# A change to a kernel

A Trainium2 kernel in Tile for eight cores. Each change is traced through the code before it is run; then its result is given, and at the end why.

## The inputs

From the reference program:

~~~python
kernel_name = 'mk_conv_seq_d2_conv_nchw512_r4_6c5825'
~~~

The reference program's inputs, by name, type and shape, before any split over the cores:

~~~text
x: bfloat16 [32, 128, 32, 32]
L0_conv_gn_w: bfloat16 [128]
L0_conv_gn_b: bfloat16 [128]
L0_conv_qkv_w: bfloat16 [384, 128]
L0_conv_qkv_b: bfloat16 [384]
L0_conv_proj_w: bfloat16 [128, 128]
L0_conv_proj_b: bfloat16 [128]
L1_conv_Wq: bfloat16 [16, 128]
L1_conv_bq: bfloat16 [16]
L1_conv_Wk: bfloat16 [16, 128]
L1_conv_bk: bfloat16 [16]
L1_conv_Wv: bfloat16 [128, 128]
L1_conv_bv: bfloat16 [128]
L1_conv_gamma: bfloat16 [1]
~~~

## The kernel

This version passes the check below.

~~~python
from concourse import mybir
import concourse.bass as bass
from concourse.masks import make_identity
BF = mybir.dt.bfloat16
F32 = mybir.dt.float32
FR = mybir.dt.float32r
ACTF = mybir.ActivationFunctionType
OP = mybir.AluOpType
AX = mybir.AxisListType
NB = 4
N = 1024
C = 128
HN = 512
SCALE = float(C) ** -0.5
def input_shard_spec():
    return {"x": (("core_a", "core_b", "hbm"), None, None, None)}
def col(ap):
    return ap.unsqueeze(1)
def merge(*gens):
    state = [[g, n, 0] for g, n in gens]
    while state:
        state.sort(key=lambda s: (s[2] + 1) / s[1])
        s = state[0]
        try:
            next(s[0])
            s[2] += 1
        except StopIteration:
            state.remove(s)
def kernel(tc, ins, outs):
    nc = tc.nc
    ins = {k: v[tuple(slice(None) for _ in v.shape)] for k, v in ins.items()}
    out = outs[0][:, :, :, :]
    x_in = ins["x"].rearrange("b c h w -> c b (h w)")
    out_v = out.rearrange("(r b) c h w -> b c r (h w)", r=8)
    from contextlib import ExitStack
    with ExitStack() as es:
        cst = es.enter_context(tc.sbuf_pool(name="cst", bufs=1))
        wk = es.enter_context(tc.sbuf_pool(name="wk", bufs=2))
        pp = es.enter_context(tc.sbuf_pool(name="pp", bufs=3))
        big = es.enter_context(tc.psum_pool(name="big", bufs=3))
        sml = es.enter_context(tc.psum_pool(name="sml", bufs=2))
        xs = []
        for b in range(NB):
            t = cst.tile([C, N], BF, name=f"x{b}")
            xs.append(t)
        nc.sync.dma_start(out=xs[0][:], in_=x_in[:, 0, :])
        w3 = cst.tile([C, 3, C], BF, name="w3")
        nc.scalar.dma_start(out=w3[:], in_=ins["L0_conv_qkv_w"].rearrange("(t p) c -> p t c", p=C))
        pw = cst.tile([C, C], BF, name="pw")
        nc.sync.dma_start(out=pw[:], in_=ins["L0_conv_proj_w"])
        vecs = cst.tile([C, 8], BF, name="vecs")
        nc.scalar.dma_start(out=vecs[:, 0:1], in_=col(ins["L0_conv_gn_w"]))
        nc.scalar.dma_start(out=vecs[:, 1:2], in_=col(ins["L0_conv_gn_b"]))
        nc.scalar.dma_start(out=vecs[:, 2:5], in_=ins["L0_conv_qkv_b"].rearrange("(t p) -> p t", p=C))
        nc.gpsimd.dma_start(out=vecs[:, 5:6], in_=col(ins["L0_conv_proj_b"]))
        nc.gpsimd.dma_start(out=vecs[:, 6:7], in_=col(ins["L1_conv_bv"]))
        nc.gpsimd.dma_start(out=vecs[:, 7:8], in_=ins["L1_conv_gamma"].unsqueeze(1).to_broadcast([C, 1]))
        wqk = cst.tile([16, 2, C], BF, name="wqk")
        nc.sync.dma_start(out=wqk[:, 0, :], in_=ins["L1_conv_Wq"])
        nc.sync.dma_start(out=wqk[:, 1, :], in_=ins["L1_conv_Wk"])
        wv1 = cst.tile([C, C], BF, name="wv1")
        nc.sync.dma_start(out=wv1[:], in_=ins["L1_conv_Wv"])
        for b in range(1, NB):
            nc.sync.dma_start(out=xs[b][:], in_=x_in[:, b, :])
        bqk = cst.tile([C, 2], BF, name="bqk")
        nc.gpsimd.memset(bqk[:], 0.0)
        for i, nm in enumerate(("L1_conv_bq", "L1_conv_bk")):
            for j in range(4):
                nc.gpsimd.dma_start(out=bqk[32 * j + 1:32 * j + 17, i:i + 1], in_=col(ins[nm]))
        ident = cst.tile([C, C], BF, name="ident")
        make_identity(nc, ident[:])
        g4 = cst.tile([C, 32, 4], F32, name="g4")
        nc.gpsimd.memset(g4[:], 0.25)
        nc.gpsimd.affine_select(out=g4[:], in_=g4[:], compare_op=OP.is_ge, fill=0.0, base=0,
                                pattern=[[-4, 32], [0, 4]], channel_multiplier=1)
        nc.gpsimd.affine_select(out=g4[:], in_=g4[:], compare_op=OP.is_ge, fill=0.0, base=3,
                                pattern=[[4, 32], [0, 4]], channel_multiplier=-1)
        sel = cst.tile([C, 4, 32], BF, name="sel")
        nc.gpsimd.memset(sel[:], 0.0)
        nc.gpsimd.memset(sel[:, :, 0:1], 1.0)
        vf = cst.tile([C, 8], F32, name="vf")
        nc.vector.tensor_copy(vf[:], vecs[:])
        bqkf = cst.tile([C, 2], F32, name="bqkf")
        nc.vector.tensor_copy(bqkf[:], bqk[:])
        for j in range(4):
            nc.vector.memset(bqkf[32 * j:32 * j + 1, 1:2], 1.0)
        mhalf = cst.tile([C, NB], F32, name="mhalf")
        nc.gpsimd.memset(mhalf[:], -0.5)
        hs = [None] * NB
        def gnorm(lo, hi):
            k = hi - lo
            ms = wk.tile([C, NB, 2], F32, name="ms")
            for b in range(lo, hi):
                st = wk.tile([C, 2, 6], F32, name="st")
                for i in range(2):
                    nc.vector.bn_stats(st[:, i, :], xs[b][:, i * HN:(i + 1) * HN])
                nc.vector.bn_aggr(ms[:, b - lo, :], st[:])
            sq = wk.tile([C, NB], F32, name="sq")
            nc.vector.tensor_mul(sq[:, :k], ms[:, :k, 0], ms[:, :k, 0])
            nc.vector.tensor_add(ms[:, :k, 1], ms[:, :k, 1], sq[:, :k])
            gp = sml.tile([C, 512], F32, name="sm")
            nc.tensor.matmul(gp[:, 0:2 * k], g4[:].rearrange("p a b -> p (a b)"),
                             ms[:, :k, :].rearrange("p a b -> p (a b)"), start=True, stop=True)
            gm = wk.tile([C, NB, 2], F32, name="gm")
            nc.vector.tensor_copy(gm[:, :k, :], gp[:, 0:2 * k].rearrange("p (a b) -> p a b", b=2))
            ve = wk.tile([C, NB], F32, name="ve")
            nc.vector.tensor_mul(sq[:, :k], gm[:, :k, 0], gm[:, :k, 0])
            nc.vector.scalar_tensor_tensor(ve[:, :k], gm[:, :k, 1], 1e-5, sq[:, :k], OP.add, OP.subtract)
            rs = wk.tile([C, NB], F32, name="rs")
            nc.gpsimd.tensor_tensor(rs[:, :k], ve[:, :k], mhalf[:, :k], OP.pow)
            aa = wk.tile([C, NB], F32, name="aa")
            bb = wk.tile([C, NB], F32, name="bb")
            nc.vector.tensor_scalar(aa[:, :k], rs[:, :k], vf[:, 0:1], None, OP.mult)
            nc.vector.tensor_mul(bb[:, :k], gm[:, :k, 0], aa[:, :k])
            nc.vector.tensor_scalar(bb[:, :k], bb[:, :k], -1.0, vf[:, 1:2], OP.mult, OP.add)
            for b in range(lo, hi):
                h = cst.tile([C, N], BF, name=f"h{b}")
                nc.vector.tensor_scalar(h[:], xs[b][:], aa[:, b - lo:b - lo + 1], bb[:, b - lo:b - lo + 1], OP.mult, OP.add)
                hs[b] = h
        gnorm(0, 1)
        p0 = sml.tile([C, 512], F32, name="sm")
        nc.tensor.matmul(p0[:, 0:128], w3[:, 0, :], w3[:, 1, :], start=True, stop=True)
        nc.tensor.matmul(p0[:, 128:129], w3[:, 1, :], vecs[:, 2:3], start=True, stop=True)
        a0 = cst.tile([C, C], BF, name="a0")
        nc.vector.tensor_scalar(a0[:], p0[:, 0:128], SCALE, None, OP.mult)
        u0 = cst.tile([C, 1], F32, name="u0")
        nc.vector.tensor_scalar(u0[:], p0[:, 128:129], SCALE, None, OP.mult)
        pT = sml.tile([C, 512], BF, name="sm")
        nc.tensor.transpose(pT[:, 0:128], pw[:], ident[:])
        nc.tensor.transpose(pT[:, 128:256], wv1[:], ident[:])
        nc.tensor.transpose(pT[:, 256:272], wqk[:, 0, :], ident[0:16, 0:16])
        nc.tensor.transpose(pT[:, 272:288], wqk[:, 1, :], ident[0:16, 0:16])
        pwT = cst.tile([C, C], BF, name="pwT")
        nc.vector.tensor_copy(pwT[:], pT[:, 0:128])
        wv1T = cst.tile([C, C], FR, name="wv1T")
        nc.vector.tensor_scalar(wv1T[:], pT[:, 128:256], vf[:, 7:8], None, OP.mult)
        wq4 = cst.tile([C, 4, 32], FR, name="wq4")
        wk4 = cst.tile([C, 4, 32], FR, name="wk4")
        zer = cst.tile([C, C], F32, name="zer")
        nc.gpsimd.memset(zer[:], 0.0)
        for w4, o in ((wq4, 256), (wk4, 272)):
            nc.vector.tensor_copy(w4[:].rearrange("p a b -> p (a b)"), zer[:])
            nc.vector.tensor_copy(w4[:, :, 1:17], pT[:, o:o + 16].unsqueeze(1).to_broadcast([C, 4, 16]))
        p1 = sml.tile([C, 512], F32, name="sm")
        nc.tensor.matmul(p1[:, 0:128], w3[:, 2, :], pwT[:], start=True, stop=True)
        nc.tensor.matmul(p1[:, 128:129], pwT[:], vecs[:, 4:5], start=True, stop=True)
        w2 = cst.tile([C, C], BF, name="w2")
        nc.vector.tensor_copy(w2[:], p1[:, 0:128])
        pbv = cst.tile([C, 1], F32, name="pbv")
        nc.vector.tensor_add(pbv[:], p1[:, 128:129], vf[:, 5:6])
        gbv = cst.tile([C, 1], F32, name="gbv")
        nc.vector.tensor_mul(gbv[:], vf[:, 6:7], vf[:, 7:8])
        vts = [cst.tile([C, 8, C + 1], BF, name=f"vt{i}") for i in range(4)]
        for t in vts:
            nc.gpsimd.memset(t[:, :, C:C + 1], 1.0)
        x1s = [None] * NB
        q4s = [None] * NB
        k4s = [None] * NB
        negs = [None] * NB
        fins = [cst.tile([C, N], BF, name=f"fin{b}") for b in range(NB)]
        evr = cst.tile([C, NB, 8, N], BF, name="every")
        lsum = cst.tile([C, NB, 8], F32, name="lsum")
        def values(lhs, rhs, vt):
            for g in range(2):
                pv = sml.tile([C, 4, C], F32, name="sm")
                for i in range(4):
                    m = g * 4 + i
                    nc.tensor.matmul(pv[:, i, :], lhs[:, m * C:(m + 1) * C], rhs[:], start=True, stop=True)
                nc.vector.tensor_copy(vt[:, g * 4:(g + 1) * 4, 0:C], pv[:])
                yield
        def attend(lhsf, rhsf, vt, resid, bias, dst, lsl):
            for hh in range(2):
                ps = []
                for p in range(4):
                    sp = big.tile([C, 2, HN], F32, name="bg")
                    for i in range(2):
                        m = 2 * p + i
                        nc.tensor.matmul(sp[:, i, :], lhsf(m), rhsf(m, hh), start=True, stop=True)
                    pt = pp.tile([C, 2, HN], BF, name=f"P{p}")
                    nc.scalar.activation(pt[:], sp[:], ACTF.Exp)
                    ps.append(pt)
                    yield
                tr = sml.tile([C, 4, C], BF, name="sm")
                o = wk.tile([C, 4, C], BF, name="o")
                for j2 in range(2):
                    av = sml.tile([C, 2, C + 1], F32, name="sm")
                    for jj in range(2):
                        j = 2 * j2 + jj
                        for m in range(8):
                            nc.tensor.matmul(av[:, jj, :], ps[m // 2][:, m % 2, j * C:(j + 1) * C], vt[:, m, :],
                                             start=m == 0, stop=m == 7)
                    rl = wk.tile([C, 2], F32, name="rl")
                    nc.vector.reciprocal(rl[:], av[:, :, C])
                    nc.vector.tensor_tensor(o[:, 2 * j2:2 * j2 + 2, :], av[:, :, 0:C],
                                            rl[:].unsqueeze(2).to_broadcast([C, 2, C]), OP.mult)
                    if lsl is not None:
                        nc.vector.tensor_copy(lsl[:, hh * 4 + 2 * j2:hh * 4 + 2 * j2 + 2], av[:, :, C])
                    yield
                for j in range(4):
                    nc.tensor.transpose(tr[:, j, :], o[:, j, :], ident[:])
                nc.vector.scalar_tensor_tensor(dst[:, hh * HN:(hh + 1) * HN], resid[:, hh * HN:(hh + 1) * HN], bias[:],
                                               tr[:].rearrange("p a b -> p (a b)"), OP.add, OP.add)
                yield
        def layer0(b):
            h = hs[b]
            t = wk.tile([C, N], BF, name="t")
            for hh in range(2):
                pt = sml.tile([C, HN], F32, name="sm")
                nc.tensor.matmul(pt[:], a0[:], h[:, hh * HN:(hh + 1) * HN], start=True, stop=True)
                nc.scalar.activation(t[:, hh * HN:(hh + 1) * HN], pt[:], ACTF.Identity, bias=u0[:])
            yield
            vt = vts[b % 2]
            yield from values(h, w2, vt)
            x1 = wk.tile([C, N], FR, name="x1", bufs=3)
            x1s[b] = x1
            yield from attend(lambda m: h[:, m * C:(m + 1) * C], lambda m, hh: t[:, hh * HN:(hh + 1) * HN],
                              vt, xs[b], pbv, x1, lsum[:, b, :])
        def rowmax(b):
            x1 = x1s[b]
            vt = vts[2 + b % 2]
            q4 = wk.tile([C, N], FR, name="q4")
            k4 = wk.tile([C, N], FR, name="k4")
            for hh in range(2):
                for w4, dst, i in ((wq4, q4, 0), (wk4, k4, 1)):
                    pq = sml.tile([C, HN], F32, name="sm")
                    nc.tensor.matmul(pq[:], w4[:].rearrange("p a b -> p (a b)"), x1[:, hh * HN:(hh + 1) * HN],
                                     start=True, stop=True)
                    nc.scalar.activation(dst[:, hh * HN:(hh + 1) * HN], pq[:], ACTF.Identity, bias=bqkf[:, i:i + 1])
                yield
            nm = wk.tile([C, 8], F32, name="nm")
            q4b = wk.tile([C, N], FR, name="q4b")
            dg = wk.tile([C, 8, C], BF, name="dg")
            for j in range(8):
                sp = big.tile([C, 2, HN], F32, name="bg")
                for i in range(2):
                    g = 32 * (2 * (j % 2) + i)
                    nc.tensor.matmul(sp[:, i, :], q4[g:g + 32, j * C:(j + 1) * C], k4[g:g + 32, i * HN:(i + 1) * HN],
                                     start=True, stop=True)
                nc.vector.tensor_reduce(nm[:, j:j + 1], sp[:], AX.XY, OP.max, negate=True)
                nc.vector.tensor_scalar(dg[:, j, :], ident[:], nm[:, j:j + 1], None, OP.mult)
                if j % 4 == 3:
                    hh = j // 4
                    pr = sml.tile([C, HN], F32, name="sm")
                    nc.tensor.matmul(pr[:], sel[:].rearrange("p a b -> p (a b)"),
                                     dg[:, hh * 4:hh * 4 + 4, :].rearrange("p a b -> p (a b)"), start=True, stop=True)
                    sl = slice(hh * HN, (hh + 1) * HN)
                    nc.vector.tensor_tensor(q4b[:, sl], q4[:, sl].bitcast(F32), pr[:], OP.add)
                yield
            yield from values(x1, wv1T, vt)
            q4s[b], k4s[b] = q4b, k4
        def layer1(b):
            q4b, k4 = q4s[b], k4s[b]
            def lf(m):
                g = 32 * (m % 4)
                return k4[g:g + 32, m * C:(m + 1) * C]
            def rf(m, hh):
                g = 32 * (m % 4)
                return q4b[g:g + 32, hh * HN:(hh + 1) * HN]
            yield from attend(lf, rf, vts[2 + b % 2], x1s[b][:].bitcast(F32), gbv, fins[b], None)
            with tc.collective(replica_groups=[list(range(8))], shared_outs=[evr[:, b, :, :]], sems=1) as cc:
                (recv,) = cc.sems
                inc = cc.remote_dma_broadcast_einops(evr[:, b, :, :], fins[b][:], remote_sem=recv, repeat="R p f -> S p R f")
                cc.wait_inc(recv, inc, acquire=[evr[:, b, :, :]])
            nc.sync.dma_start(out=out_v[b], in_=evr[:, b, :, :])
            yield
        U0, UM, U1 = 17, 12, 15
        merge((layer0(0), U0))
        gnorm(1, NB)
        merge((layer0(1), U0), (rowmax(0), UM))
        merge((layer0(2), U0), (rowmax(1), UM), (layer1(0), U1))
        merge((layer0(3), U0), (rowmax(2), UM), (layer1(1), U1))
        merge((rowmax(3), UM), (layer1(2), U1))
        merge((layer1(3), U1))
~~~

## The check

Each version is built for the chip and then run in the instruction-level simulator with its race detector on. The run must end, and the outputs must be finite and agree with the reference within bounds. A version can fail by a data race, a semaphore race, a deadlock, NaN or inf, wrong values, a read of memory that it has not written, or a refusal by the build. The simulator fills memory that was never written with NaN and refuses most reads of bytes that still belong to an earlier tile. Tile gives a tile its slot at its first write; tiles of one tag take their slots in the order in which the code first writes them, while other ready work may be reordered; a deadlock over slots is found when the kernel is built.

## Change 1, to the kernel above

~~~diff
--- before.py
+++ after.py
@@ -36,9 +36,10 @@
     with ExitStack() as es:
         cst = es.enter_context(tc.sbuf_pool(name="cst", bufs=1))
         wk = es.enter_context(tc.sbuf_pool(name="wk", bufs=2))
-        pp = es.enter_context(tc.sbuf_pool(name="pp", bufs=3))
+        pp = es.enter_context(tc.sbuf_pool(name="pp", bufs=2))
         big = es.enter_context(tc.psum_pool(name="big", bufs=3))
-        sml = es.enter_context(tc.psum_pool(name="sml", bufs=2))
+        mxp = es.enter_context(tc.psum_pool(name="mxp", bufs=1))
+        sml = es.enter_context(tc.psum_pool(name="sml", bufs=3))
         xs = []
         for b in range(NB):
             t = cst.tile([C, N], BF, name=f"x{b}")
@@ -115,7 +116,7 @@
             nc.vector.tensor_scalar(bb[:, :k], bb[:, :k], -1.0, vf[:, 1:2], OP.mult, OP.add)
             for b in range(lo, hi):
                 h = cst.tile([C, N], BF, name=f"h{b}")
-                nc.vector.tensor_scalar(h[:], xs[b][:], aa[:, b - lo:b - lo + 1], bb[:, b - lo:b - lo + 1], OP.mult, OP.add)
+                (nc.vector if b == 0 else nc.gpsimd).tensor_scalar(h[:], xs[b][:], aa[:, b - lo:b - lo + 1], bb[:, b - lo:b - lo + 1], OP.mult, OP.add)
                 hs[b] = h
         gnorm(0, 1)
         p0 = sml.tile([C, 512], F32, name="sm")
@@ -150,124 +151,216 @@
         nc.vector.tensor_add(pbv[:], p1[:, 128:129], vf[:, 5:6])
         gbv = cst.tile([C, 1], F32, name="gbv")
         nc.vector.tensor_mul(gbv[:], vf[:, 6:7], vf[:, 7:8])
-        vts = [cst.tile([C, 8, C + 1], BF, name=f"vt{i}") for i in range(4)]
+        vts = [cst.tile([C, 8, C + 1], BF, name=f"vt{i}") for i in range(8)]
         for t in vts:
             nc.gpsimd.memset(t[:, :, C:C + 1], 1.0)
         x1s = [None] * NB
-        q4s = [None] * NB
-        k4s = [None] * NB
-        negs = [None] * NB
         fins = [cst.tile([C, N], BF, name=f"fin{b}") for b in range(NB)]
-        evr = cst.tile([C, NB, 8, N], BF, name="every")
-        lsum = cst.tile([C, NB, 8], F32, name="lsum")
-        def values(lhs, rhs, vt):
-            for g in range(2):
-                pv = sml.tile([C, 4, C], F32, name="sm")
-                for i in range(4):
-                    m = g * 4 + i
-                    nc.tensor.matmul(pv[:, i, :], lhs[:, m * C:(m + 1) * C], rhs[:], start=True, stop=True)
-                nc.vector.tensor_copy(vt[:, g * 4:(g + 1) * 4, 0:C], pv[:])
-                yield
-        def attend(lhsf, rhsf, vt, resid, bias, dst, lsl):
-            for hh in range(2):
-                ps = []
-                for p in range(4):
-                    sp = big.tile([C, 2, HN], F32, name="bg")
-                    for i in range(2):
-                        m = 2 * p + i
-                        nc.tensor.matmul(sp[:, i, :], lhsf(m), rhsf(m, hh), start=True, stop=True)
-                    pt = pp.tile([C, 2, HN], BF, name=f"P{p}")
-                    nc.scalar.activation(pt[:], sp[:], ACTF.Exp)
-                    ps.append(pt)
-                    yield
+        rls = cst.tile([C, 2, NB, 8], F32, name="rls")
+        wq4f = wq4[:].rearrange("p a b -> p (a b)")
+        wk4f = wk4[:].rearrange("p a b -> p (a b)")
+        self_ = sel[:].rearrange("p a b -> p (a b)")
+        def values(lhs, rhs, vt, g, eng):
+            pv = sml.tile([C, 4, C], F32, name="sm")
+            for i in range(4):
+                m = g * 4 + i
+                nc.tensor.matmul(pv[:, i, :], lhs[:, m * C:(m + 1) * C], rhs[:], start=True, stop=True)
+            if eng is nc.scalar:
+                nc.scalar.copy(vt[:, g * 4:(g + 1) * 4, 0:C], pv[:])
+            else:
+                eng.tensor_copy(vt[:, g * 4:(g + 1) * 4, 0:C], pv[:])
+        class Attend:
+            def __init__(self, tag, b, lhsf, rhsf, vt, resid, bias, dst, rl):
+                self.tag, self.b, self.lhsf, self.rhsf, self.vt = tag, b, lhsf, rhsf, vt
+                self.resid, self.bias, self.dst, self.rl = resid, bias, dst, rl
+                self.ps = {}
+                self.o = {}
+            def scores(self, k):
+                hh, p = divmod(k, 4)
+                pt = pp.tile([C, 2, HN], BF, name=f"P{self.tag}{p}")
+                sps = []
+                for i in range(2):
+                    m = 2 * p + i
+                    sp = big.tile([C, HN], F32, name="bg")
+                    nc.tensor.matmul(sp[:], self.lhsf(m), self.rhsf(m, hh), start=True, stop=True)
+                    sps.append(sp)
+                for i in range(2):
+                    nc.scalar.activation(pt[:, i, :], sps[i][:], ACTF.Exp)
+                self.ps[hh, p] = pt
+            def av(self, q, part):
+                hh, j2 = divmod(q, 2)
+                if part == 0:
+                    self.avt = sml.tile([C, 2, C + 1], F32, name="sm")
+                j = 2 * j2 + part
+                for m in range(8):
+                    nc.tensor.matmul(self.avt[:, part, :], self.ps[hh, m // 2][:, m % 2, j * C:(j + 1) * C],
+                                     self.vt[:, m, :], start=m == 0, stop=m == 7)
+                if part == 1:
+                    if j2 == 0:
+                        self.o[hh] = wk.tile([C, 4, C], BF, name=f"o{self.tag}")
+                    rl = self.rl[:, 2 * q:2 * q + 2]
+                    nc.vector.reciprocal(rl, self.avt[:, :, C])
+                    nc.vector.tensor_tensor(self.o[hh][:, 2 * j2:2 * j2 + 2, :], self.avt[:, :, 0:C],
+                                            rl.unsqueeze(2).to_broadcast([C, 2, C]), OP.mult)
+            def back(self, hh):
                 tr = sml.tile([C, 4, C], BF, name="sm")
-                o = wk.tile([C, 4, C], BF, name="o")
-                for j2 in range(2):
-                    av = sml.tile([C, 2, C + 1], F32, name="sm")
-                    for jj in range(2):
-                        j = 2 * j2 + jj
-                        for m in range(8):
-                            nc.tensor.matmul(av[:, jj, :], ps[m // 2][:, m % 2, j * C:(j + 1) * C], vt[:, m, :],
-                                             start=m == 0, stop=m == 7)
-                    rl = wk.tile([C, 2], F32, name="rl")
-                    nc.vector.reciprocal(rl[:], av[:, :, C])
-                    nc.vector.tensor_tensor(o[:, 2 * j2:2 * j2 + 2, :], av[:, :, 0:C],
-                                            rl[:].unsqueeze(2).to_broadcast([C, 2, C]), OP.mult)
-                    if lsl is not None:
-                        nc.vector.tensor_copy(lsl[:, hh * 4 + 2 * j2:hh * 4 + 2 * j2 + 2], av[:, :, C])
-                    yield
                 for j in range(4):
-                    nc.tensor.transpose(tr[:, j, :], o[:, j, :], ident[:])
-                nc.vector.scalar_tensor_tensor(dst[:, hh * HN:(hh + 1) * HN], resid[:, hh * HN:(hh + 1) * HN], bias[:],
+                    nc.tensor.transpose(tr[:, j, :], self.o[hh][:, j, :], ident[:])
+                sl = slice(hh * HN, (hh + 1) * HN)
+                nc.vector.scalar_tensor_tensor(self.dst[:, sl], self.resid[:, sl], self.bias[:],
                                                tr[:].rearrange("p a b -> p (a b)"), OP.add, OP.add)
-                yield
-        def layer0(b):
-            h = hs[b]
-            t = wk.tile([C, N], BF, name="t")
-            for hh in range(2):
-                pt = sml.tile([C, HN], F32, name="sm")
-                nc.tensor.matmul(pt[:], a0[:], h[:, hh * HN:(hh + 1) * HN], start=True, stop=True)
-                nc.scalar.activation(t[:, hh * HN:(hh + 1) * HN], pt[:], ACTF.Identity, bias=u0[:])
-            yield
-            vt = vts[b % 2]
-            yield from values(h, w2, vt)
-            x1 = wk.tile([C, N], FR, name="x1", bufs=3)
-            x1s[b] = x1
-            yield from attend(lambda m: h[:, m * C:(m + 1) * C], lambda m, hh: t[:, hh * HN:(hh + 1) * HN],
-                              vt, xs[b], pbv, x1, lsum[:, b, :])
-        def rowmax(b):
-            x1 = x1s[b]
-            vt = vts[2 + b % 2]
-            q4 = wk.tile([C, N], FR, name="q4")
-            k4 = wk.tile([C, N], FR, name="k4")
-            for hh in range(2):
-                for w4, dst, i in ((wq4, q4, 0), (wk4, k4, 1)):
+        class Max:
+            def __init__(self, b):
+                self.b, self.x1, self.vt = b, x1s[b], vts[4 + b]
+                self.q4 = wk.tile([C, N], FR, name="q4", bufs=3)
+                self.k4 = wk.tile([C, N], FR, name="k4", bufs=4)
+                self.nm = wk.tile([C, 8], F32, name="nm")
+                self.q4b = wk.tile([C, N], FR, name="q4b", bufs=3)
+                self.dg = wk.tile([C, 8, C], BF, name="dg")
+            def qk(self, hh):
+                sl = slice(hh * HN, (hh + 1) * HN)
+                for w4, dst, i in ((wk4f, self.k4, 1), (wq4f, self.q4, 0)):
                     pq = sml.tile([C, HN], F32, name="sm")
-                    nc.tensor.matmul(pq[:], w4[:].rearrange("p a b -> p (a b)"), x1[:, hh * HN:(hh + 1) * HN],
-                                     start=True, stop=True)
-                    nc.scalar.activation(dst[:, hh * HN:(hh + 1) * HN], pq[:], ACTF.Identity, bias=bqkf[:, i:i + 1])
-                yield
-            nm = wk.tile([C, 8], F32, name="nm")
-            q4b = wk.tile([C, N], FR, name="q4b")
-            dg = wk.tile([C, 8, C], BF, name="dg")
-            for j in range(8):
-                sp = big.tile([C, 2, HN], F32, name="bg")
+                    nc.tensor.matmul(pq[:], w4, self.x1[:, sl], start=True, stop=True)
+                    nc.scalar.activation(dst[:, sl], pq[:], ACTF.Identity, bias=bqkf[:, i:i + 1])
+            def smax(self, j):
+                sp = mxp.tile([C, 2, HN], F32, name="mx")
                 for i in range(2):
                     g = 32 * (2 * (j % 2) + i)
-                    nc.tensor.matmul(sp[:, i, :], q4[g:g + 32, j * C:(j + 1) * C], k4[g:g + 32, i * HN:(i + 1) * HN],
-                                     start=True, stop=True)
-                nc.vector.tensor_reduce(nm[:, j:j + 1], sp[:], AX.XY, OP.max, negate=True)
-                nc.vector.tensor_scalar(dg[:, j, :], ident[:], nm[:, j:j + 1], None, OP.mult)
-                if j % 4 == 3:
-                    hh = j // 4
-                    pr = sml.tile([C, HN], F32, name="sm")
-                    nc.tensor.matmul(pr[:], sel[:].rearrange("p a b -> p (a b)"),
-                                     dg[:, hh * 4:hh * 4 + 4, :].rearrange("p a b -> p (a b)"), start=True, stop=True)
-                    sl = slice(hh * HN, (hh + 1) * HN)
-                    nc.vector.tensor_tensor(q4b[:, sl], q4[:, sl].bitcast(F32), pr[:], OP.add)
-                yield
-            yield from values(x1, wv1T, vt)
-            q4s[b], k4s[b] = q4b, k4
-        def layer1(b):
-            q4b, k4 = q4s[b], k4s[b]
-            def lf(m):
+                    nc.tensor.matmul(sp[:, i, :], self.q4[g:g + 32, j * C:(j + 1) * C],
+                                     self.k4[g:g + 32, i * HN:(i + 1) * HN], start=True, stop=True)
+                nc.vector.tensor_reduce(self.nm[:, j:j + 1], sp[:], AX.XY, OP.max, negate=True)
+                nc.gpsimd.tensor_scalar(self.dg[:, j, :], ident[:], self.nm[:, j:j + 1], None, OP.mult)
+            def sel(self, hh):
+                pr = sml.tile([C, HN], F32, name="sm")
+                nc.tensor.matmul(pr[:], self_, self.dg[:, hh * 4:hh * 4 + 4, :].rearrange("p a b -> p (a b)"),
+                                 start=True, stop=True)
+                sl = slice(hh * HN, (hh + 1) * HN)
+                nc.vector.tensor_tensor(self.q4b[:, sl], self.q4[:, sl].bitcast(F32), pr[:], OP.add)
+            def lf(self, m):
                 g = 32 * (m % 4)
-                return k4[g:g + 32, m * C:(m + 1) * C]
-            def rf(m, hh):
+                return self.k4[g:g + 32, m * C:(m + 1) * C]
+            def rf(self, m, hh):
                 g = 32 * (m % 4)
-                return q4b[g:g + 32, hh * HN:(hh + 1) * HN]
-            yield from attend(lf, rf, vts[2 + b % 2], x1s[b][:].bitcast(F32), gbv, fins[b], None)
-            with tc.collective(replica_groups=[list(range(8))], shared_outs=[evr[:, b, :, :]], sems=1) as cc:
+                return self.q4b[g:g + 32, hh * HN:(hh + 1) * HN]
+        def make_t(b, hh, t):
+            pt = sml.tile([C, HN], F32, name="sm")
+            nc.tensor.matmul(pt[:], a0[:], hs[b][:, hh * HN:(hh + 1) * HN], start=True, stop=True)
+            nc.scalar.activation(t[:, hh * HN:(hh + 1) * HN], pt[:], ACTF.Identity, bias=u0[:])
+        def send(b):
+            evr = wk.tile([C, 8, N], BF, name="every")
+            with tc.collective(replica_groups=[list(range(8))], shared_outs=[evr[:]], sems=1) as cc:
                 (recv,) = cc.sems
-                inc = cc.remote_dma_broadcast_einops(evr[:, b, :, :], fins[b][:], remote_sem=recv, repeat="R p f -> S p R f")
-                cc.wait_inc(recv, inc, acquire=[evr[:, b, :, :]])
-            nc.sync.dma_start(out=out_v[b], in_=evr[:, b, :, :])
-            yield
-        U0, UM, U1 = 17, 12, 15
-        merge((layer0(0), U0))
-        gnorm(1, NB)
-        merge((layer0(1), U0), (rowmax(0), UM))
-        merge((layer0(2), U0), (rowmax(1), UM), (layer1(0), U1))
-        merge((layer0(3), U0), (rowmax(2), UM), (layer1(1), U1))
-        merge((rowmax(3), UM), (layer1(2), U1))
-        merge((layer1(3), U1))
+                inc = cc.remote_dma_broadcast_einops(evr[:], fins[b][:], remote_sem=recv, repeat="R p f -> S p R f")
+                cc.wait_inc(recv, inc, acquire=[evr[:]])
+            nc.sync.dma_start(out=out_v[b], in_=evr[:])
+        done = {}
+        step = [0]
+        def ready(u, lag=1):
+            return u in done and done[u] + lag <= step[0]
+        att0, att1, mx = {}, {}, {}
+        def prep(b):
+            t = wk.tile([C, N], BF, name="t")
+            x1s[b] = wk.tile([C, N], FR, name="x1", bufs=4)
+            h = hs[b]
+            att0[b] = Attend("a", b, lambda m: h[:, m * C:(m + 1) * C], lambda m, hh: t[:, hh * HN:(hh + 1) * HN],
+                             vts[b], xs[b], pbv, x1s[b], rls[:, 0, b, :])
+            return t
+        ts = {0: prep(0)}
+        with tc.manual_schedule(engines={mybir.EngineType.PE, mybir.EngineType.Activation, mybir.EngineType.DVE}):
+            for hh in range(2):
+                make_t(0, hh, ts[0])
+                done["T", 0, hh] = -5
+            for g in range(2):
+                values(hs[0], w2, vts[0], g, nc.vector)
+                done["V", 0, g] = -5
+            gn_done = False
+            kl, ke = 0, 0
+            avq, todo = [], []
+            for b in range(NB):
+                if b:
+                    todo += [("T", b, 0), ("T", b, 1), ("V", b, 0), ("V", b, 1)]
+            def can(u):
+                k, b, i = u
+                if k in ("T", "V"):
+                    return kl >= 8 * (b - 1) + 4 and gn_done
+                if k == "B0":
+                    return ready(("A0", b, 2 * i + 1))
+                if k == "B1":
+                    return ready(("A1", b, 2 * i + 1))
+                if k == "QK":
+                    return ready(("B0", b, i))
+                if k == "W":
+                    return ready(("B0", b, i))
+                if k == "SM":
+                    return ready(("QK", b, 1)) and (i == 0 or ("SM", b, i - 1) in done)
+                if k == "SEL":
+                    return ready(("SM", b, 4 * i + 3))
+            def run(u):
+                k, b, i = u
+                done[u] = step[0]
+                if k == "T":
+                    if i == 0:
+                        ts[b] = prep(b)
+                    make_t(b, i, ts[b])
+                elif k == "V":
+                    values(hs[b], w2, vts[b], i, nc.vector)
+                elif k == "B0":
+                    att0[b].back(i)
+                elif k == "B1":
+                    att1[b].back(i)
+                    if i == 1:
+                        send(b)
+                elif k == "QK":
+                    if i == 0:
+                        mx[b] = Max(b)
+                    mx[b].qk(i)
+                elif k == "W":
+                    values(x1s[b], wv1T, vts[4 + b], i, nc.vector)
+                elif k == "SEL":
+                    mx[b].sel(i)
+            todo += [(k, b, i) for b in range(NB) for k in ("B0", "QK", "W", "SEL", "B1") for i in range(2)]
+            sms = [("SM", b, i) for b in range(NB) for i in range(8)]
+            while todo or avq or kl < 8 * NB or ke < 8 * NB:
+                if kl < 8 * NB and ready(("T", kl // 8, 1), 0):
+                    b = kl // 8
+                    att0[b].scores(kl % 8)
+                    kl += 1
+                    if kl % 4 == 0:
+                        hh = (kl // 4 + 1) % 2
+                        avq += [(step[0], "A0", b, 2 * hh), (step[0], "A0", b, 2 * hh + 1)]
+                if not gn_done and kl >= 2:
+                    gnorm(1, NB)
+                    gn_done = True
+                avs = []
+                if avq and avq[0][0] < step[0]:
+                    avs.append(avq.pop(0)[1:])
+                def av(u, part):
+                    (att0 if u[0] == "A0" else att1)[u[1]].av(u[2], part)
+                for u in avs:
+                    av(u, 0)
+                if sms and can(sms[0]):
+                    u = sms.pop(0)
+                    mx[u[1]].smax(u[2])
+                    done[u] = step[0]
+                if ke < 8 * NB and ready(("SEL", ke // 8, (ke % 8) // 4)):
+                    b = ke // 8
+                    if ke % 8 == 0:
+                        att1[b] = Attend("b", b, mx[b].lf, mx[b].rf, vts[4 + b], x1s[b][:].bitcast(F32), gbv,
+                                         fins[b], rls[:, 1, b, :])
+                    att1[b].scores(ke % 8)
+                    ke += 1
+                    if ke % 4 == 0:
+                        hh = (ke // 4 + 1) % 2
+                        avq += [(step[0], "A1", b, 2 * hh), (step[0], "A1", b, 2 * hh + 1)]
+                for u in avs:
+                    av(u, 1)
+                    done[u] = step[0]
+                n = 0
+                for u in list(todo):
+                    if n < 3 and can(u):
+                        run(u)
+                        todo.remove(u)
+                        n += 1
+                step[0] += 1
+                assert step[0] < 1000
~~~

### Trace

1. Hunks in order.
 - Pools: `pp` 3→2, new `mxp` (PSUM, 1 buffer), `sml` 2→3. `big` stays at 3, but its tiles shrink to `[C, HN]`.
 - `gnorm`: h1..h3 move to GpSimd.
 - `vts` grows 4→8; `rls` replaces `lsum` and `rl`; `evr` moves to `wk` with two slots.
 - Generators become `Attend`, `Max`, `send`. New tags are `Pa0..3`, `Pb0..3`, `oa`, `ob`, `mx`, `every`; `q4` has 3 buffers, `k4` 4, `q4b` 3, `x1` 4.
 - `merge` gives way to a step loop under `tc.manual_schedule` for PE, Activation and DVE.

2. Space. PSUM: `big` is 3 × 2 KiB, `mx` is 1 × 4 KiB and `sm` is 3 × 2 KiB. That is 3 + 2 + 3 = 8 banks, exactly full. SBUF per partition: `every` shrinks from 64 to 32 KiB, the P tags take 8 × 2 × 2 = 32, `vts` about 16.5, `q4`+`k4`+`q4b`+`x1` 12+16+12+16 = 56, and `xs`, `h`, `fins` 24. With `t`, `dg`, `o` and the constants the total is near 180 KiB, well under about 208.

3. Slot cycles. With three engines in written order, a cycle needs a tile whose last access is written in or after the instruction that first writes its slot's successor. `Pa0` of half n is written at step s and its successor, two halves on, no earlier than s+8. The half's two av entries join `avq` at s+3. One entry is served per step. Each stream adds at most two per four steps. Let a busy period start at t0 and the entries arrive d steps later. Each stream has then added at most 2·(floor(d/4)+1), so service ends by t0 + 4·floor(d/4) + 4, at most four steps after arrival. The last read is in step s+7 or before. `Pb` has the same bound. Two buffers suffice, even when both streams finish a half in the same step.

4. `sm` slots. Does anything take an `sm` slot while `avt` is half filled? Between `av(u, 0)` and `av(u, 1)` lie only `smax` (tag `mx`) and `scores` (tag `bg`). Every other `sm` tile is filled and drained inside one call, `qk` doing so twice. `avt` has 2 × 129 × 4 = 1032 bytes, inside one bank. Its second group's `start` clears the bank's bits, but the first group has finished all eight matmuls, so its data stays.

5. `mx` with one buffer. `smax(j+1)` on PE must follow the `tensor_reduce` of j, which is written earlier on DVE. It is a stall, with no cycle. Row tiles: j=0 puts g=0 in bank 0 and g=32 in bank 1; j=1 puts g=64 and g=96 in the same banks only after release. In layer 1, consecutive row groups write separate `bg` tiles, which are separate banks. The Trainium skill's PSUM page says that different row tiles cannot access the same PSUM bank at the same time; both uses satisfy it.

6. Loop, first trips. Step 0: `done["T", 0, 1] = -5`, so `scores(0)` runs. Step 1: `kl` = 2, so `gnorm(1, NB)` sets hs[1..3] before any T. Step 3: `kl` = 4 appends A0 (0,0) and (0,1), since `(4 // 4 + 1) % 2` = 0. T(1,0), T(1,1), V(1,0) run; V(1,1) runs in step 4. Steps 4 and 5 serve the avs; B0(0,0) follows the lag, in step 6. Step 7: `kl` = 8 gives hh = 1. Its avs run in steps 8 and 9, then B0(0,1) in 10, QK(0,1) in 11, and SM(0,0) from 12.

7. Are values written before they are read? For b=1, `vts[1]` is filled in steps 3 and 4, and its first av is after `kl` = 12. For `vts[4 + b]`, W depends only on B0 and precedes SEL in `todo` for the same b. Even with `n < 3`, an eligible W is taken before SEL, and `att1` scores require SEL. `values` with g=i reads x1 columns of half i, covered by `("B0", b, i)`. `smax` needs all of `k4`, covered by `ready(("QK", b, 1))`. `q4b` half hh is covered by `(ke % 8) // 4`. The `rls` slices are written by `reciprocal` just before their read.

8. `wk` rotations. `t` of b takes the slot of b−2: T(b) needs `kl >= 8 * (b - 1) + 4`, past the last scores of b−2 at `kl` = 8(b−1). `q4` of 3 takes slot 0: QK(3,0) needs `kl` ≥ 28, while SEL(0,1) falls near step 20. `q4b` of 3 takes slot 0: SEL(3,0) is no earlier than about step 40, while `att1[0]` scores run from about 17 to 25. `dg` of b+2 comes at least eight SM steps after the last SM of b, and SEL of lower b stands early in `todo`. `oa` and `ob` are reused two halves later, after `back` has been taken. `x1` and `k4` are never reused.

9. GpSimd work. `tensor_scalar` for h and `dg` uses only SBUF operands (`xs`, `aa`, `bb`, `ident`, `nm`), so its lack of PSUM access is respected. Does DVE wait in a circle on it? `rs` by `pow` depends on earlier DVE output only. `dg` depends on the preceding reduce, and PE consumes it in a later step. No wait runs backwards.

10. `every` with two slots. `send(2)` lands peers' rows in the bytes of `send(0)`, which this core's output DMA may still read. Does anything hold a faster peer? The broadcast sits in `tc.collective(... shared_outs=[evr[:]], sems=1)`, whose peers wait for ready signals. The slot release depends on the sync DMA that reads it, and the declared output is the whole tile. All cores run the same order, so addresses agree. The body of the collective is not printed; the declared buffer is what carries this ordering. `fins[b]` stays distinct per b, and B1(b,0) precedes B1(b,1) in `todo`, so both halves are written before the send.

11. Ending and names. `todo` empties as each predicate becomes true; the last unit is B1(3,1), well short of 1000 steps. `self_` is formed outside class `Max`, so its method `sel` hides no tile that is needed. `prep` binds its own `h` and `t`, so the lambdas do not drift with b.

12. Weighing. Step 3 removes the tightest slot risk with one step to spare, and no read precedes its writer. The riskiest new access is the peer write into a reused `every` slot; `shared_outs=[evr[:]]` closes it through the ready handshake. What remains is an unseen detail of the collective or of the manual schedule. The forecast is that the version passes.

Verdict before the run: it passes the check (chance of passing: 83 in 100).

### Result

The version passed the check.

## Why change 1 passed

A near version deadlocked:

~~~text
concourse.bass_interp.DeadlockException: Deadlock detected!
Tile k4_951 (needed by I-957, InstActivation from kernel.py::226) is waiting for a slot of tag 'k4' (without tag= or offset=, a tile's tag is its name) of pool 'wk' (bufs=2); all of that tag's slots are held by k4_419, k4_629.
Tile bg_991 (needed by I-992, InstMatmult from kernel.py::186) is waiting for a slot of tag 'bg' (without tag= or offset=, a tile's tag is its name) of pool 'big' (bufs=3); all of that tag's slots are held by bg_968, bg_970, bg_989.
If the tiles on a line above must be live at the same time, raise bufs= for their tag or give some of them another tag.
[cut]
~~~

From that version to this one (the hunks that bear on the fault; 3 others are left out):

~~~diff
--- before.py
+++ after.py
@@ -152,10 +152,9 @@
         gbv = cst.tile([C, 1], F32, name="gbv")
         nc.vector.tensor_mul(gbv[:], vf[:, 6:7], vf[:, 7:8])
-        vts = [cst.tile([C, 8, C + 1], BF, name=f"vt{i}") for i in range(4)]
+        vts = [cst.tile([C, 8, C + 1], BF, name=f"vt{i}") for i in range(8)]
         for t in vts:
             nc.gpsimd.memset(t[:, :, C:C + 1], 1.0)
         x1s = [None] * NB
         fins = [cst.tile([C, N], BF, name=f"fin{b}") for b in range(NB)]
-        evr = cst.tile([C, NB, 8, N], BF, name="every")
         rls = cst.tile([C, 2, NB, 8], F32, name="rls")
         wq4f = wq4[:].rearrange("p a b -> p (a b)")
@@ -213,9 +212,9 @@
         class Max:
             def __init__(self, b):
-                self.b, self.x1, self.vt = b, x1s[b], vts[2 + b % 2]
-                self.q4 = wk.tile([C, N], FR, name="q4")
-                self.k4 = wk.tile([C, N], FR, name="k4")
+                self.b, self.x1, self.vt = b, x1s[b], vts[4 + b]
+                self.q4 = wk.tile([C, N], FR, name="q4", bufs=3)
+                self.k4 = wk.tile([C, N], FR, name="k4", bufs=4)
                 self.nm = wk.tile([C, 8], F32, name="nm")
-                self.q4b = wk.tile([C, N], FR, name="q4b")
+                self.q4b = wk.tile([C, N], FR, name="q4b", bufs=3)
                 self.dg = wk.tile([C, 8, C], BF, name="dg")
             def qk(self, hh):
@@ -317,5 +317,5 @@
                     mx[b].qk(i)
                 elif k == "W":
-                    values(x1s[b], wv1T, vts[2 + b % 2], i, nc.vector)
+                    values(x1s[b], wv1T, vts[4 + b], i, nc.vector)
                 elif k == "SEL":
                     mx[b].sel(i)
@@ -347,5 +347,5 @@
                     b = ke // 8
                     if ke % 8 == 0:
-                        att1[b] = Attend("b", b, mx[b].lf, mx[b].rf, vts[2 + b % 2], x1s[b][:].bitcast(F32), gbv,
+                        att1[b] = Attend("b", b, mx[b].lf, mx[b].rf, vts[4 + b], x1s[b][:].bitcast(F32), gbv,
                                          fins[b], rls[:, 1, b, :])
                     att1[b].scores(ke % 8)
~~~

The easiest place to break was the reuse of layer-1 buffers, because the loop reaches image 2's layer 0 before it has written all of image 0's layer-1 scores. Counting steps by hand, `("QK", 2, 0)` falls in step 23, while `att1[0].scores` runs in steps 18 to 25.

The near version gives `k4` two slots. Its third tile, first written in step 23, therefore needs image 0's slot ahead of the `lf` reads of image 0's `k4` in steps 24 and 25. The printed message agrees: `k4_951` waits on `k4_419` and `k4_629`. Under `tc.manual_schedule` the later Exp activations likely stand behind that stalled activation, so `bg_991` finds all three `bg` slots held. The check's text gives the slot rule: a slot is granted at first write. The `tc.manual_schedule` line names the three engines, and the message fits written order on them. `name="k4", bufs=4` gives each of the four images its own slot.

A second hazard sat behind it (not run). With `vts[2 + b % 2]`, `("W", 2, 0)` also falls in step 23 and would overwrite image 0's values. `A1` units (0,2) and (0,3) read those in steps 26 and 27, so wrong values would be likely. `vts[4 + b]` removes this.

On a chip. No chip run of this version is shown, and a pass in the simulator leaves that open.

The trace in hindsight. The forecast was right. Step 8 decided it: "`x1` and `k4` are never reused", which is true with four slots and four images. It did not work out that two `k4` slots would close a cycle. Step 7 named `vts[4 + b]` but tested only write before read, not overwriting.

Step 6 is false in "QK(0,1) in 11, and SM(0,0) from 12". In step 11 `kl` reaches 12, and T(2,0), T(2,1), V(2,0) use up `n < 3`. QK(0,1) runs in step 12 and SM(0,0) in step 13. Step 9 is also inexact in saying that `rs` depends on earlier DVE output only: `pow` reads `mhalf` too, which an earlier GpSimd `memset` writes, and no circle follows from it.

Step 10 rested on the unprinted collective body. The pass settles that doubt, and the one about the manual schedule, for the simulator only.

To carry over. When a hand-ordered loop interleaves two layers over several images, place each tag's next first write and the old tile's last read on the step count, including any per-step cap such as `n < 3`. For buffers shared by index, such as `vts`, check overwriting the same way, since no slot wait protects them.
